# A change to a kernel

A Trainium2 kernel in raw Bass. Each change is traced through the code before it is run; then its result is given, and at the end why.

## The inputs

The reference program's inputs, by name, type and shape:

~~~text
x: float32 [4096, 128]
adj: float32 [4096, 4096]
L0_gnn_kernel: float32 [128, 128]
L0_gnn_bias: float32 [128]
L0_gnn_beta: float32 [4096]
L1_gnn_H_v: float32 [128, 1]
L2_gnn_W: float32 [128, 256]
L2_gnn_b: float32 [128]
L3_gnn_Wq: float32 [128, 128]
L3_gnn_bq: float32 [128]
L3_gnn_Wk: float32 [128, 128]
L3_gnn_bk: float32 [128]
L3_gnn_Wv: float32 [128, 128]
L3_gnn_bv: float32 [128]
L3_gnn_Ws: float32 [128, 128]
L3_gnn_bs: float32 [128]
L3_gnn_Wb: float32 [384, 1]
~~~

## The kernel

This version passes the check below. Parts that the changes do not touch are left out, as marked.

~~~python
from contextlib import ExitStack
import numpy as np
import concourse.bass as bass
from concourse import mybir
F32 = mybir.dt.float32
BF16 = mybir.dt.bfloat16
ALU = mybir.AluOpType
ACT = mybir.ActivationFunctionType
AX = mybir.AxisListType
P = 128
N = 4096
T = N // P
NB = 8
BW = N // NB
TB = BW // P
NQ = 4
MQ = T // NQ
H = 4
C = P // H
PW = 2 * P
NP = N // PW
EPS = 1e-5
NEG = -1e30
SCALE = float(np.float32(1.0) / np.float32(np.sqrt(C)))
def build(nc, x, adj, adj_blocks, k0, b0, beta, hv, w2, b2, wq, bq, wkvs, bkvs, wb, out, kv_table):
    ctx = ExitStack()
    with ctx:
        def sb(name, shape, dt=F32):
            return ctx.enter_context(nc.sbuf_tensor(name, shape, dt))
        def sem(name):
            return ctx.enter_context(nc.semaphore(name))
# ... lines 32 to 37 left out
        ident = sb("ident", [P, P])
        ones = sb("ones", [P, P])
        zeros = sb("zeros", [P, P])
# ... lines 41 to 53 left out
        h_t = sb("h_t", [P, 2, P])
        hT = sb("hT", [P, 2, P])
        aggT = sb("aggT", [P, BW])
        work = sb("work", [P, 30 * 1024])
        ring = work[:, 0:4 * 4096].rearrange("p (q m n) -> p q m n", q=NQ, m=MQ)
        selfterm = work[:, 16384:20480].rearrange("p (t f) -> p t f", t=T)
        degp = work[:, 20480:22528].rearrange("p (q n) -> p q n", q=NQ)
# ... lines 61 to 70 left out
        den = work[:, 23556:23558]
        rden = work[:, 23558:23560]
        xnew = work[:, 23680:23808]
        S = work[:, 0:16384].rearrange("p (j h m) -> p j h m", j=NP, h=H)
        vstore = work[:, 16384:20480].rearrange("p (j c f) -> p j c f", j=NP, c=2)
        qT = work[:, 20480:24576]
        kvg = work[:, 24576:25088].rearrange("p (c f) -> p c f", c=2)
        mrow = work[:, 25088:25344]
        mneg = work[:, 25344:25600]
        kT = work[:, 25600:25856]
        qz = work[:, 25856:26368].rearrange("p (h n) -> p h n", h=H)
# ... lines 82 to 91 left out
        xr = h_sb
        ps = ctx.enter_context(nc.psum_tensor("ps", [P, 8, 512], F32))
        ld = sem("ld")
        cst = sem("cst")
        chain = sem("chain")
        block = ctx.enter_context(nc.Block())
        stat_done = [sem(f"stat_done{k}") for k in range(4)]
# ... lines 99 to 107 left out
        slot_full = {k: [sem(f"slot_full{k}_{q}") for q in range(NQ)] for k in (0, 2)}
        slot_used = {k: [sem(f"slot_used{k}_{q}") for q in range(NQ)] for k in (0, 2)}
        slot_summed = [sem(f"slot_summed{q}") for q in range(NQ)]
# ... lines 111 to 125 left out
        kv_stored = [sem("kv_stored0"), sem("kv_stored1")]
        qz_ready = sem("qz_ready")
        g_full = sem("g_full")
        kT_done = sem("kT_done")
        kT_out = sem("kT_out")
        v_kept = sem("v_kept")
        m_used = sem("m_used")
# ... lines 133 to 136 left out
        sum_used = sem("sum_used")
# ... lines 138 to 144 left out
        o_done = sem("o_done")
        o_used = sem("o_used")
# ... lines 147 to 149 left out
        fin_out = sem("fin_out")
        primed = [agg_out[0], agg_out[2], up_used[0], up_used[2], up_done[0], up_done[2], deg_done, kT_done,
                  kT_out, v_kept, m_used, s_done, s_out, eT_done, sum_used, pv3_pair, eT_act, eT_dve, oT_out,
                  o_done, o_used]
        link_ln = [sem(f"link_ln{k}") for k in range(4)]
        link_x = sem("link_x")
        link_up = {k: sem(f"link_up{k}") for k in (0, 2)}
# ... lines 157 to 162 left out
        NLD = 16
        def wait(eng, s, value):
            if isinstance(value, int) and value <= 0:
                return
            eng.wait_ge(s, value)
        def settle(eng):
            eng.nop(nofuse=True)
        def each_tile(eng, body, n=T):
            body(0, 0)
            body(1, 1)
            with eng.Fori(1, n // 2) as i:
                body(2 * i, 0)
                body(2 * i + 1, 1)
        class Link:
            def __init__(self, dve, s, per, turn=0):
                self.dve, self.s, self.per, self.base, self.n = dve, s, per, per * turn, 0
            def __call__(self, ins):
# ... lines 180 to 184 left out
            def end(self):
                assert self.n == self.per, self.n
        @block.sync
        def _(sp):
# ... lines 189 to 197 left out
            for j, (w, b) in enumerate(zip(wkvs, bkvs)):
                sp.dma_start(wkvs_sb[:, j * P:(j + 1) * P], w).then_inc(ld, 16)
                sp.dma_start(bkvs_bc[:, j * P:(j + 1) * P],
                             b.rearrange("(a f) -> a f", a=1).to_broadcast([P, P])).then_inc(ld, 16)
            def stream(k):
                for q in range(NQ):
                    if k == 2:
                        sp.wait_ge(pv_used, T)
                    sp.dma_start(ring[:, q, :, :], adj_blocks[q, :, :]
                                 .rearrange("p (m n) -> p m n", m=MQ)).then_inc(slot_full[k][q], 16)
                with sp.Fori(1, NB) as nb:
                    for q in range(NQ):
                        sp.wait_ge(slot_used[k][q] if q < NQ - 1 else agg_done[k], nb)
                        if k == 0:
                            sp.wait_ge(slot_summed[q], nb)
                        sp.dma_start(ring[:, q, :, :], adj_blocks[bass.ds(nb * NQ + q, 1), :, :]
                                     .rearrange("a p (m n) -> p (a m) n", m=MQ)).then_inc(slot_full[k][q], 16)
            stream(0)
            sp.wait_ge(up_used[0], 1 + NB)
            for b in range(2):
                sp.dma_start(rows[:, b, :], adj[b * P:(b + 1) * P, :]).then_inc(row_full[b], 16)
            with sp.Fori(1, T // 2) as i:
                for b in range(2):
                    sp.wait_ge(prod_ready, 2 * i + b - 1)
                    sp.wait_ge(neg_ready, 2 * i + b - 1)
                    sp.dma_start(rows[:, b, :], adj[bass.ds((2 * i + b) * P, P), :]).then_inc(row_full[b], 16)
            stream(2)
            with sp.Fori(0, T // 2) as i:
                for b in range(2):
                    sp.wait_ge(post_done[3], 2 * i + b + 1)
                    sp.dma_start(kv_table[bass.ds((2 * i + b) * P, P), :], kvrow[:, b, :]).then_inc(kv_stored[b], 16)
            for b in range(2):
                sp.wait_ge(kv_stored[b], 16 * (T // 2))
            def load_pairs(t):
                with sp.Fori(0, NP) as j:
                    g = t * NP + j
                    sp.wait_ge(kT_done, 1 + g)
                    sp.wait_ge(v_kept, 1 + g)
                    sp.wait_ge(m_used, 1 + g)
                    sp.dma_start(kvg[:, :, :], kv_table[bass.ds(j * PW, PW), :]
                                 .rearrange("(c p) f -> p c f", p=P)).then_inc(g_full, 16)
                    sp.dma_start(mrow[:, :], adj[bass.ds(t * P, P), bass.ds(j * PW, PW)]).then_inc(g_full, 16)
            def store(t):
                sp.wait_ge(fin_ready, t + 1)
                sp.dma_start(out[bass.ds(t * P, P), :], x_sb[:, t, :]).then_inc(fin_out, 16)
            load_pairs(0)
            with sp.Fori(1, T) as t:
                load_pairs(t)
                store(t - 1)
            store(T - 1)
            sp.wait_ge(fin_out, 16 * T)
        @block.gpsimd
        def _(pool):
            for s in primed:
                pool.sem_inc(s, 1)
            nc.gpsimd.memset(ident[:, :], 0.0).then_inc(cst, 1)
            nc.gpsimd.memset(ones[:, :], 1.0).then_inc(cst, 1)
            nc.gpsimd.memset(zeros[:, :], 0.0).then_inc(cst, 1)
            nc.gpsimd.memset(hmask[:, :], 1.0).then_inc(cst, 1)
            pool.wait_ge(cst, 4)
            nc.gpsimd.affine_select(out=ident[:, :], in_=ident[:, :], compare_op=ALU.not_equal, fill=1.0,
                                    base=0, pattern=[[-1, P]], channel_multiplier=1).then_inc(cst, 1)
            nc.gpsimd.affine_select(out=hmask[:, :], in_=hmask[:, :], compare_op=ALU.is_ge, fill=0.0,
                                    base=0, pattern=[[-C, H]], channel_multiplier=1).then_inc(cst, 1)
            pool.wait_ge(cst, 6)
            nc.gpsimd.affine_select(out=hmask[:, :], in_=hmask[:, :], compare_op=ALU.is_ge, fill=0.0,
                                    base=C - 1, pattern=[[C, H]], channel_multiplier=-1).then_inc(cst, 1)
            pool.wait_ge(post_done[1], T)
            def product(t, b):
                pool.wait_ge(row_full[b], 16 * ((t - b) // 2 + 1) if isinstance(t, int) else 8 * (t - b) + 16)
                wait(pool, pT_done, 8 * (t - 1))
                nc.gpsimd.tensor_tensor(logit[:, b, :], rows[:, b, :], score[:, :], ALU.mult).then_inc(prod_ready, 1)
            each_tile(pool, product)
            with pool.Fori(0, T) as t:
                with pool.Fori(0, NP) as j:
                    g = t * NP + j
                    pool.wait_ge(g_full, 32 * g + 32)
                    nc.gpsimd.tensor_copy(vstore[:, bass.ds(j, 1), :, :].rearrange("p a c f -> p (a c) f"),
                                          kvg[:, :, P:2 * P]).then_inc(v_kept, 1)
                pool.wait_ge(v_kept, 1 + t * NP + NP)
                settle(pool)
                with pool.Fori(0, NP) as j:
                    g = t * NP + j
                    pool.wait_ge(pv3_pair, 1 + g)
                    nc.gpsimd.tensor_copy(vs[:, :, :], vstore[:, bass.ds(j, 1), :, :]
                                          .rearrange("p a c f -> p (a c) f")).then_inc(vs_ready, 1)
        @block.scalar
        def _(act):
            def normalise(k):
                act.wait_ge(var_ready[k], 1)
                nc.scalar.activation(lnw[:, 3, :], lnw[:, 2, :], ACT.Sqrt).then_inc(std_ready[k], 1)
                act.wait_ge(ln_ready[k], 1)
                def relu(t, b):
                    wait(act, tr_done[k], t - 1)
                    if k < 3:
                        wait(act, ht_copied[k], t - 1)
                    nc.scalar.activation(h_t[:, b, :], x_sb[:, t, :], ACT.Relu, bias=nmean[:, bass.ds(t, 1)],
                                         scale=rstd[:, bass.ds(t, 1)]).then_inc(ht_ready[k], 1)
                each_tile(act, relu)
            def aggregate(k):
                with act.Fori(0, NB) as nb:
                    act.wait_ge(agg_done[k], nb + 1)
                    act.wait_ge(up_done[k], 1 + nb)
                    nc.scalar.activation(aggT[:, :], ps[:, 0, :], ACT.Copy).then_inc(agg_out[k], 1)
# ... lines 302 to 327 left out
            normalise(2)
            aggregate(2)
            normalise(3)
            with act.Fori(0, T) as t:
                with act.Fori(0, NP) as j:
                    g = t * NP + j
                    act.wait_ge(kT_done, g + 2)
                    act.wait_ge(s_done, 1 + 2 * g)
                    nc.scalar.activation(kT[:, :], ps[:, 0, 0:PW], ACT.Copy).then_inc(kT_out, 1)
                act.wait_ge(max_ready, t + 1)
                with act.Fori(0, NP) as j:
                    g = t * NP + j
                    act.wait_ge(eT_done, 1 + 2 * g)
                    act.wait_ge(sum_used, 1 + g)
                    for h in range(H):
                        ins = nc.scalar.activation(e[:, h, :], S[:, bass.ds(j, 1), h, :].rearrange("p a m -> p (a m)"),
# ... lines 344 to 356 left out
        def _(dve):
            dve.wait_ge(ld, 16 * NLD)
            dve.wait_ge(cst, 7)
            nc.vector.tensor_scalar(hvb[:, :], ones[:, :], hv_sb[:, 0:1], None, ALU.mult).then_inc(hvb_ready, 1)
            def row_stats(k, nb):
                for j in range(TB):
                    ins = nc.vector.bn_stats(stats[:, TB * nb + j, :], x_sb[:, TB * nb + j, :])
                ins.then_inc(stat_done[k], 1)
            def moments(k, count):
                dve.wait_ge(stat_done[k], count)
                link = Link(dve, link_ln[k], 8)
                a, d, v, sd = (lnw[:, n, :] for n in range(4))
                me, mo, ve, vo = (stats[:, :, n] for n in (1, 4, 2, 5))
                link(nc.vector.tensor_tensor(d, me, mo, ALU.subtract))
                link(nc.vector.tensor_tensor(a, ve, vo, ALU.add))
                link(nc.vector.tensor_tensor(d, d, d, ALU.mult))
                link(nc.vector.tensor_scalar(a, a, 1.0 / P, EPS, ALU.mult, ALU.add))
                link(nc.vector.scalar_tensor_tensor(v, d, 0.25, a, ALU.mult, ALU.add))
                nc.vector.tensor_tensor(a, me, mo, ALU.add).then_inc(var_ready[k], 1)
                dve.wait_ge(var_ready[k], 1)
                dve.wait_ge(std_ready[k], 1)
                link(nc.vector.reciprocal(rstd[:, :], sd))
                link(nc.vector.scalar_tensor_tensor(nmean[:, :], a, -0.5, rstd[:, :], ALU.mult, ALU.mult))
                link(nc.vector.tensor_copy(lnw[:, 1, :], rstd[:, :]))
                link.end()
                nc.vector.tensor_copy(lnw[:, 0, :], nmean[:, :]).then_inc(ln_ready[k], 1)
            def node_terms(k):
                def tile(t, b):
                    dve.wait_ge(ht_ready[k], t + 1)
                    if k < 3:
                        nc.vector.tensor_copy(h_sb[:, t, :], h_t[:, b, :]).then_inc(ht_copied[k], 1)
                    dve.wait_ge(tr_done[k], t + 1)
                    wait(dve, proj_done[k], t - 1)
                    nc.vector.tensor_copy(hT[:, b, :], ps[:, b, 0:P]).then_inc(hT_ready[k], 1)
                    dve.wait_ge(proj_done[k], t + 1)
                    got = ps[:, 2 + b, 0:P]
                    if k == 0:
                        ins = nc.vector.tensor_scalar(selfterm[:, t, :], got, beta_sb[:, bass.ds(t, 1)], None, ALU.mult)
                    elif k == 1:
                        ins = nc.vector.tensor_copy(score[:, bass.ds(t * P, P)], got)
                    elif k == 2:
                        ins = nc.vector.tensor_tensor(selfterm[:, t, :], got, b2_bc[:, :], ALU.add)
                    else:
                        if not isinstance(t, int):
                            dve.wait_ge(kv_stored[b], 8 * (t - b))
                        nc.vector.tensor_tensor(kvrow[:, b, :], ps[:, 2 + b, 0:2 * P], bkvs_bc[:, 0:2 * P], ALU.add)
                        nc.vector.tensor_tensor(xr[:, t, :], ps[:, 2 + b, 2 * P:3 * P], bkvs_bc[:, 2 * P:3 * P], ALU.add)
                        ins = nc.vector.tensor_scalar(qT[:, bass.ds(t * P, P)], ps[:, 4 + b, 0:P], bq_sb[:, 0:1],
                                                      None, ALU.add)
                    ins.then_inc(post_done[k], 1)
                each_tile(dve, tile)
            def update(k):
                with dve.Fori(0, NB) as nb:
                    link = Link(dve, link_up[k], 5 if k == 0 else 2, nb)
                    xs = x_sb[:, bass.ds(nb * TB, TB), :]
                    own = selfterm[:, bass.ds(nb * TB, TB), :]
                    got = ps[:, 1, :].rearrange("p (t f) -> p t f", t=TB)
                    if k == 0:
                        for q in range(NQ):
                            dve.wait_ge(slot_full[k][q], 16 * nb + 16)
                            if q == 0:
                                dve.wait_ge(deg_done, 1 + nb)
                            nc.vector.tensor_reduce(degp[:, q, :], ring[:, q, :, :].rearrange("p m n -> p n m"),
                                                    AX.X, ALU.add).then_inc(slot_summed[q], 1)
                        dve.wait_ge(deg_done, nb + 2)
                        link(nc.vector.tensor_tensor(inv, ps[:, 6, 0:TB], beta_sb[:, bass.ds(nb * TB, TB)], ALU.add))
                        link(nc.vector.reciprocal(inv, inv))
                        dve.wait_ge(up_done[k], nb + 2)
                        nc.vector.tensor_tensor(upd, got, own, ALU.add).then_inc(up_used[k], 1)
                        dve.wait_ge(up_used[k], nb + 2)
                        link(nc.vector.tensor_tensor(upd2, upd, inv.rearrange("p (t a) -> p t a", a=1)
# ... lines 428 to 441 left out
            moments(0, NB)
            node_terms(0)
            update(0)
            moments(1, NB)
            node_terms(1)
            def mask_and_max(t, b):
                dve.wait_ge(row_full[b], 16 * (t // 2) + 16 if isinstance(t, int) else 8 * (t - b) + 16)
                nc.vector.tensor_scalar(neg, rows[:, b, :], 0.0, NEG, ALU.is_equal, ALU.mult).then_inc(neg_ready, 1)
                dve.wait_ge(neg_ready, t + 1)
                dve.wait_ge(prod_ready, t + 1)
# ... lines 452 to 484 left out
            some, rl = sm[:, 20:24], sm[:, 24:28]
            z = [sm[:, 38:39], sm[:, 39:40], sm[:, 40:41]]
            ez, nb_ = sm[:, 41:42], sm[:, 42:43]
            with dve.Fori(0, T) as t:
                link = Link(dve, link_3s, 14, t)
                nc.vector.memset(rmax, -3.0e38)
                nc.vector.memset(total, 0.0)
                nc.vector.tensor_tensor(qz[:, :, :], qT[:, bass.ds(t * P, P)].rearrange("p (a n) -> p a n", a=1)
                                        .to_broadcast([P, H, P]), hmask[:, :].rearrange("p (h a) -> p h a", a=1)
                                        .to_broadcast([P, H, P]), ALU.mult).then_inc(qz_ready, 1)
                dve.wait_ge(qz_ready, t + 1)
                settle(dve)
                with dve.Fori(0, NP) as j:
                    g = t * NP + j
                    step = Link(dve, link_3a, 2, g)
                    dve.wait_ge(g_full, 32 * g + 32)
                    nc.vector.tensor_scalar(mneg[:, :], mrow[:, :], 0.0, NEG, ALU.is_equal, ALU.mult).then_inc(m_used, 1)
                    dve.wait_ge(m_used, g + 2)
                    for f in range(2):
                        dve.wait_ge(s_done, 2 * g + f + 2)
# ... lines 505 to 513 left out
                    step.end()
                nc.vector.tensor_scalar(nmax, rmax, -SCALE, None, ALU.mult).then_inc(max_ready, 1)
                link(nc.vector.tensor_scalar(some, rmax, 0.5 * NEG, None, ALU.is_gt))
                with dve.Fori(0, NP) as j:
                    g = t * NP + j
                    dve.wait_ge(ex_ready, g + 1)
                    nc.vector.tensor_tensor(total, total, part, ALU.add).then_inc(sum_used, 1)
                    dve.wait_ge(eT_done, 1 + 2 * g + 2)
                    dve.wait_ge(pv3_pair, 1 + g)
                    nc.vector.tensor_copy(eT[:, 1, :, :], ps[:, 4, :].rearrange("p (h n) -> p h n", h=H)).then_inc(eT_dve, 1)
                dve.wait_ge(sum_used, 1 + t * NP + NP)
                link(nc.vector.reciprocal(rl, total))
                link(nc.vector.tensor_tensor(rl, rl, some, ALU.mult))
                link(nc.vector.tensor_copy(fin[:, :], xr[:, t, :]))
                dve.wait_ge(o_done, t + 2)
                nc.vector.tensor_tensor(o[:, :].rearrange("p (c h) -> p h c", h=H),
                                        ps[:, 6, 0:P].rearrange("p (h c) -> p h c", h=H),
# ... lines 531 to 552 left out
        def _(pe):
            mm = nc.tensor.matmul
            pe.wait_ge(cst, 7)
            pe.wait_ge(ld, 16 * NLD)
            pe.wait_ge(hvb_ready, 1)
            def project(k):
                def tile(t, b):
                    pe.wait_ge(ht_ready[k], t + 1)
                    wait(pe, hT_ready[k], t - 1)
                    nc.tensor.transpose(ps[:, b, 0:P], h_t[:, b, :], ident[:, :]).then_inc(tr_done[k], 1)
                    pe.wait_ge(hT_ready[k], t + 1)
                    wait(pe, post_done[k], t - 1)
                    got = ps[:, 2 + b, 0:P]
                    if k == 0:
                        ins = mm(got, hT[:, b, :], k0_sb[:, :], start=True, stop=True)
                    elif k == 1:
                        ins = mm(got, hvb[:, :], hT[:, b, :], start=True, stop=True)
                    elif k == 2:
                        ins = mm(got, hT[:, b, :], w2_sb[:, 0, :], start=True, stop=True)
                    else:
                        mm(ps[:, 2 + b, 0:3 * P], hT[:, b, :], wkvs_sb[:, :], start=True, stop=True)
                        ins = mm(ps[:, 4 + b, 0:P], wq_sb[:, :], hT[:, b, :], start=True, stop=True)
                    ins.then_inc(proj_done[k], 1)
                each_tile(pe, tile)
            def aggregate(k):
                pe.wait_ge(ht_copied[k], T)
                pe.wait_ge(post_done[k], T)
                with pe.Fori(0, NB) as nb:
                    pe.wait_ge(agg_out[k], 1 + nb)
                    for q in range(NQ):
                        pe.wait_ge(slot_full[k][q], 16 * nb + 16)
# ... lines 584 to 587 left out
                            ins.then_inc(slot_used[k][q], 1)
                    ins.then_inc(agg_done[k], 1)
                    pe.wait_ge(up_used[k], 1 + nb)
                    if k == 0:
                        for q in range(NQ):
                            pe.wait_ge(slot_summed[q], nb + 1)
                        for j in range(TB):
                            for q in range(NQ):
# ... lines 596 to 631 left out
            project(2)
            aggregate(2)
            project(3)
            with pe.Fori(0, T) as t:
                pe.wait_ge(qz_ready, t + 1)
                settle(pe)
                with pe.Fori(0, NP) as j:
                    g = t * NP + j
                    pe.wait_ge(g_full, 32 * g + 32)
                    pe.wait_ge(kT_out, 1 + g)
                    for c in range(2):
                        ins = nc.tensor.transpose(ps[:, 0, c * P:(c + 1) * P], kvg[:, c, 0:P], ident[:, :])
                    ins.then_inc(kT_done, 1)
                    pe.wait_ge(kT_out, g + 2)
                    pe.wait_ge(s_out, 1 + 2 * g)
                    for f in range(2):
                        for u in range(2):
                            ins = mm(ps[:, 1 + f, u * PW:(u + 1) * PW], qz[:, 2 * f + u, :], kT[:, :], start=True, stop=True)
                        ins.then_inc(s_done, 1)
                pe.wait_ge(oT_out, 1 + t)
                mm(ps[:, 5, 0:P], zeros[:, :], ident[:, :], start=True, stop=False)
                with pe.Fori(0, NP) as j:
                    g = t * NP + j
                    pe.wait_ge(ex_ready, g + 1)
                    for c, s in enumerate((eT_act, eT_dve)):
                        pe.wait_ge(s, 1 + g)
# ... lines 658 to 669 left out
                pe.wait_ge(o_used, 1 + t)
                nc.tensor.transpose(ps[:, 6, 0:P], outT[:, :], ident[:, :]).then_inc(o_done, 1)
def kernel(**inputs):
    import concourse.bacc as bacc
    from concourse.bass_utils import run_bass_kernel_spmd
    i = {n: np.asarray(v) for n, v in inputs.items()}
    blocks = np.ascontiguousarray(i["adj"].reshape(NB, BW, NQ, MQ, P).transpose(0, 2, 4, 3, 1)).reshape(NB * NQ, P, MQ * BW)
    arrays = {
        "x": i["x"], "adj": i["adj"], "adj_blocks": blocks,
        "k0": i["L0_gnn_kernel"], "b0": i["L0_gnn_bias"], "beta": i["L0_gnn_beta"],
        "hv": i["L1_gnn_H_v"], "w2": np.ascontiguousarray(i["L2_gnn_W"].T), "b2": i["L2_gnn_b"],
        "wq": i["L3_gnn_Wq"], "bq": i["L3_gnn_bq"], "wk": i["L3_gnn_Wk"], "bk": i["L3_gnn_bk"],
# ... lines 682 to 685 left out
    a = {n: nc.dram_tensor("in_" + n, v.shape, mybir.dt.from_np(v.dtype), kind="ExternalInput").ap()
         for n, v in arrays.items()}
    out = nc.dram_tensor("out_x", (N, P), F32, kind="ExternalOutput").ap()
    kv_table = nc.dram_tensor("kv_table", (N, 2 * P), F32, kind="Internal").ap()
    build(nc, a["x"], a["adj"], a["adj_blocks"], a["k0"], a["b0"], a["beta"], a["hv"], a["w2"], a["b2"],
          a["wq"], a["bq"], (a["wk"], a["wv"], a["ws"]), (a["bk"], a["bv"], a["bs"]), a["wb"], out, kv_table)
    r = run_bass_kernel_spmd(nc, [{"in_" + n: np.ascontiguousarray(v) for n, v in arrays.items()}], core_ids=[0])
    return r.results[0]["out_x"]
~~~

## The check

Each version is built for the chip and then run in the instruction-level simulator with its race detector on. The run must end, and the outputs must be finite and agree with the reference within bounds. A version can fail by a data race, a semaphore race, a deadlock, NaN or inf, wrong values, a read of memory that it has not written, or a refusal by the build. The simulator fills memory that was never written with NaN and refuses most reads of bytes that still belong to an earlier tile.

## Change 1, to the kernel above

~~~diff
--- before.py
+++ after.py
@@ -4,6 +4,7 @@
 from concourse import mybir
 F32 = mybir.dt.float32
 BF16 = mybir.dt.bfloat16
+I32 = mybir.dt.int32
 ALU = mybir.AluOpType
 ACT = mybir.ActivationFunctionType
 AX = mybir.AxisListType
@@ -19,10 +20,12 @@
 C = P // H
 PW = 2 * P
 NP = N // PW
+NC = N // P
+ZERO_ROW = NB * P * T * TB
 EPS = 1e-5
 NEG = -1e30
 SCALE = float(np.float32(1.0) / np.float32(np.sqrt(C)))
-def build(nc, x, adj, adj_blocks, k0, b0, beta, hv, w2, b2, wq, bq, wkvs, bkvs, wb, out, kv_table):
+def build(nc, x, adj, adj_rows, k0, b0, beta, hv, w2, b2, wq, bq, wkvs, bkvs, wb, out, kv_table):
     ctx = ExitStack()
     with ctx:
         def sb(name, shape, dt=F32):
@@ -54,7 +57,32 @@
         h_t = sb("h_t", [P, 2, P])
         hT = sb("hT", [P, 2, P])
         aggT = sb("aggT", [P, BW])
-        work = sb("work", [P, 30 * 1024])
+        work = sb("work", [P, 30 * 1024 + 512])
+        tri = sb("tri", [P, P], BF16)
+        ones_b = sb("ones_b", [P, P], BF16)
+        iota_s = sb("iota_s", [P, P, T], BF16)
+        iota_c = sb("iota_c", [P, NC, T], BF16)
+        iota_m = sb("iota_m", [P, T], BF16)
+        iota_p = sb("iota_p", [P, 1])
+        gate = sb("gate", [P, TB, T])
+        iota_j = sb("iota_j", [P, TB, NP])
+        row0 = sb("row0", [P, T])
+        seen = sb("seen", [P, TB, T])
+        flag = sb("flag", [P, TB, T], BF16)
+        pos = sb("pos", [P, TB, T])
+        run = sb("run", [P, TB, T])
+        stage = sb("stage", [P, 2, 2], I32)
+        posi = sb("posi", [P, TB, T], I32)
+        sloti = sb("sloti", [P, TB, T], I32)
+        slot = sb("slot", [P, TB, T], BF16)
+        chunk = sb("chunk", [P, TB, T], BF16)
+        more = sb("more", [P, TB, NP])
+        pairs = sb("pairs", [P, T])
+        ends = sb("ends", [P, T])
+        bounds = sb("bounds", [P, T + 1], I32)
+        idxf = sb("idxf", [P, 2, NC])
+        node_idx = sb("node_idx", [P, T, NC], I32)
+        adj_idx = sb("adj_idx", [P, T, NC], I32)
         ring = work[:, 0:4 * 4096].rearrange("p (q m n) -> p q m n", q=NQ, m=MQ)
         selfterm = work[:, 16384:20480].rearrange("p (t f) -> p t f", t=T)
         degp = work[:, 20480:22528].rearrange("p (q n) -> p q n", q=NQ)
@@ -71,11 +99,13 @@
         den = work[:, 23556:23558]
         rden = work[:, 23558:23560]
         xnew = work[:, 23680:23808]
+        onehot = work[:, 23560:27656].bitcast(BF16).rearrange("p (b s m) -> p b s m", b=2, s=P)
+        coded = work[:, 27656:30728].bitcast(BF16).rearrange("p (b v c m) -> p b v c m", b=2, v=3, c=NC)
         S = work[:, 0:16384].rearrange("p (j h m) -> p j h m", j=NP, h=H)
         vstore = work[:, 16384:20480].rearrange("p (j c f) -> p j c f", j=NP, c=2)
         qT = work[:, 20480:24576]
         kvg = work[:, 24576:25088].rearrange("p (c f) -> p c f", c=2)
-        mrow = work[:, 25088:25344]
+        ag = work[:, 25088:25344].rearrange("p (c n) -> p c n", c=2)
         mneg = work[:, 25344:25600]
         kT = work[:, 25600:25856]
         qz = work[:, 25856:26368].rearrange("p (h n) -> p h n", h=H)
@@ -92,6 +122,22 @@
         xr = h_sb
         ps = ctx.enter_context(nc.psum_tensor("ps", [P, 8, 512], F32))
         ld = sem("ld")
+        iotas = sem("iotas")
+        seen_done = sem("seen_done")
+        flag_ready = sem("flag_ready")
+        place_done = sem("place_done")
+        place_read = sem("place_read")
+        coded_ready = sem("coded_ready")
+        list_done = sem("list_done")
+        list_read = sem("list_read")
+        lists_ready = sem("lists_ready")
+        link_i = sem("link_i")
+        link_t = sem("link_t")
+        link_l = sem("link_l")
+        more_done = sem("more_done")
+        pads = sem("pads")
+        staged = [sem("staged0"), sem("staged1")]
+        agT_done = sem("agT_done")
         cst = sem("cst")
         chain = sem("chain")
         block = ctx.enter_context(nc.Block())
@@ -150,7 +196,8 @@
         fin_out = sem("fin_out")
         primed = [agg_out[0], agg_out[2], up_used[0], up_used[2], up_done[0], up_done[2], deg_done, kT_done,
                   kT_out, v_kept, m_used, s_done, s_out, eT_done, sum_used, pv3_pair, eT_act, eT_dve, oT_out,
-                  o_done, o_used]
+                  o_done, o_used, agT_done, place_read, list_read, list_read, list_done,
+                  list_done]
         link_ln = [sem(f"link_ln{k}") for k in range(4)]
         link_x = sem("link_x")
         link_up = {k: sem(f"link_up{k}") for k in (0, 2)}
@@ -173,6 +220,13 @@
             with eng.Fori(1, n // 2) as i:
                 body(2 * i, 0)
                 body(2 * i + 1, 1)
+        def tile_pairs(eng, t):
+            first = eng.value_load(bounds[0:1, bass.ds(t, 1)], min_val=0, max_val=T * NP - 1)
+            end = eng.value_load(bounds[0:1, bass.ds(t + 1, 1)], min_val=1, max_val=T * NP)
+            return first, end
+        def within(g, first):
+            return nc.s_assert_within(g - first, 0, NP - 1,
+                                      skip_runtime_bounds_check_because="a tile has at most N neighbours")
         class Link:
             def __init__(self, dve, s, per, turn=0):
                 self.dve, self.s, self.per, self.base, self.n = dve, s, per, per * turn, 0
@@ -199,19 +253,20 @@
                 sp.dma_start(wkvs_sb[:, j * P:(j + 1) * P], w).then_inc(ld, 16)
                 sp.dma_start(bkvs_bc[:, j * P:(j + 1) * P],
                              b.rearrange("(a f) -> a f", a=1).to_broadcast([P, P])).then_inc(ld, 16)
+            def block_rows(nb, q):
+                return adj_rows[bass.ds(nb * (P * T * TB), P * T * TB), :].rearrange(
+                    "(p m t) n -> p m (t n)", p=P, m=T)[:, q * MQ:(q + 1) * MQ, :]
             def stream(k):
                 for q in range(NQ):
                     if k == 2:
                         sp.wait_ge(pv_used, T)
-                    sp.dma_start(ring[:, q, :, :], adj_blocks[q, :, :]
-                                 .rearrange("p (m n) -> p m n", m=MQ)).then_inc(slot_full[k][q], 16)
+                    sp.dma_start(ring[:, q, :, :], block_rows(0, q)).then_inc(slot_full[k][q], 16)
                 with sp.Fori(1, NB) as nb:
                     for q in range(NQ):
                         sp.wait_ge(slot_used[k][q] if q < NQ - 1 else agg_done[k], nb)
                         if k == 0:
                             sp.wait_ge(slot_summed[q], nb)
-                        sp.dma_start(ring[:, q, :, :], adj_blocks[bass.ds(nb * NQ + q, 1), :, :]
-                                     .rearrange("a p (m n) -> p (a m) n", m=MQ)).then_inc(slot_full[k][q], 16)
+                        sp.dma_start(ring[:, q, :, :], block_rows(nb, q)).then_inc(slot_full[k][q], 16)
             stream(0)
             sp.wait_ge(up_used[0], 1 + NB)
             for b in range(2):
@@ -222,34 +277,35 @@
                     sp.wait_ge(neg_ready, 2 * i + b - 1)
                     sp.dma_start(rows[:, b, :], adj[bass.ds((2 * i + b) * P, P), :]).then_inc(row_full[b], 16)
             stream(2)
+            sp.dma_start(kv_table[N:N + 1, 0:P], zeros[0:1, :]).then_inc(pads, 16)
+            sp.dma_start(kv_table[N:N + 1, P:2 * P], zeros[0:1, :]).then_inc(pads, 16)
             with sp.Fori(0, T // 2) as i:
                 for b in range(2):
                     sp.wait_ge(post_done[3], 2 * i + b + 1)
                     sp.dma_start(kv_table[bass.ds((2 * i + b) * P, P), :], kvrow[:, b, :]).then_inc(kv_stored[b], 16)
-            for b in range(2):
-                sp.wait_ge(kv_stored[b], 16 * (T // 2))
-            def load_pairs(t):
-                with sp.Fori(0, NP) as j:
-                    g = t * NP + j
-                    sp.wait_ge(kT_done, 1 + g)
-                    sp.wait_ge(v_kept, 1 + g)
-                    sp.wait_ge(m_used, 1 + g)
-                    sp.dma_start(kvg[:, :, :], kv_table[bass.ds(j * PW, PW), :]
-                                 .rearrange("(c p) f -> p c f", p=P)).then_inc(g_full, 16)
-                    sp.dma_start(mrow[:, :], adj[bass.ds(t * P, P), bass.ds(j * PW, PW)]).then_inc(g_full, 16)
             def store(t):
                 sp.wait_ge(fin_ready, t + 1)
                 sp.dma_start(out[bass.ds(t * P, P), :], x_sb[:, t, :]).then_inc(fin_out, 16)
-            load_pairs(0)
-            with sp.Fori(1, T) as t:
-                load_pairs(t)
-                store(t - 1)
-            store(T - 1)
+            with sp.Fori(0, T) as t:
+                store(t)
             sp.wait_ge(fin_out, 16 * T)
         @block.gpsimd
         def _(pool):
             for s in primed:
                 pool.sem_inc(s, 1)
+            nc.gpsimd.iota(iota_s[:, :, :], [[1, P], [0, T]], 0, 0, True).then_inc(iotas, 1)
+            nc.gpsimd.iota(iota_c[:, :, :], [[1, NC], [0, T]], 0, 0, True).then_inc(iotas, 1)
+            nc.gpsimd.iota(iota_m[:, :], [[1, T]], 0, 0, True).then_inc(iotas, 1)
+            nc.gpsimd.iota(iota_p[:, :], [[1, 1]], 0, 1, True).then_inc(iotas, 1)
+            nc.gpsimd.iota(iota_j[:, :, :], [[0, TB], [PW, NP]], 0, 0, True).then_inc(iotas, 1)
+            nc.gpsimd.iota(row0[:, :], [[P * T * TB, NB], [1, TB]], -ZERO_ROW, 0, True).then_inc(iotas, 1)
+            nc.gpsimd.memset(ones_b[:, :], 1.0).then_inc(iotas, 1)
+            nc.gpsimd.memset(tri[:, :], 1.0).then_inc(iotas, 1)
+            nc.gpsimd.memset(gate[:, :, :], 1.0).then_inc(iotas, 1)
+            pool.wait_ge(iotas, 9)
+            nc.gpsimd.memset(gate[:, :, 0:1], 0.0).then_inc(iotas, 1)
+            nc.gpsimd.affine_select(out=tri[:, :], in_=tri[:, :], compare_op=ALU.is_gt, fill=0.0,
+                                    base=0, pattern=[[1, P]], channel_multiplier=-1).then_inc(iotas, 1)
             nc.gpsimd.memset(ident[:, :], 0.0).then_inc(cst, 1)
             nc.gpsimd.memset(ones[:, :], 1.0).then_inc(cst, 1)
             nc.gpsimd.memset(zeros[:, :], 0.0).then_inc(cst, 1)
@@ -268,16 +324,35 @@
                 wait(pool, pT_done, 8 * (t - 1))
                 nc.gpsimd.tensor_tensor(logit[:, b, :], rows[:, b, :], score[:, :], ALU.mult).then_inc(prod_ready, 1)
             each_tile(pool, product)
+            pool.wait_ge(pads, 32)
+            pool.wait_ge(lists_ready, 1)
+            for b in range(2):
+                pool.wait_ge(kv_stored[b], 16 * (T // 2))
             with pool.Fori(0, T) as t:
-                with pool.Fori(0, NP) as j:
-                    g = t * NP + j
-                    pool.wait_ge(g_full, 32 * g + 32)
+                first, end = tile_pairs(pool, t)
+                with pool.Fori(first, end) as g:
+                    j = within(g, first)
+                    pool.wait_ge(kT_done, 1 + g)
+                    pool.wait_ge(agT_done, 1 + g)
+                    for c in range(2):
+                        nc.gpsimd.tensor_copy(stage[:, c, 0:1], node_idx[:, bass.ds(t, 1), bass.ds(2 * j + c, 1)]
+                                              .rearrange("p a c -> p (a c)"))
+                        nc.gpsimd.tensor_copy(stage[:, c, 1:2], adj_idx[:, bass.ds(t, 1), bass.ds(2 * j + c, 1)]
+                                              .rearrange("p a c -> p (a c)")).then_inc(staged[c], 1)
+                        pool.wait_ge(staged[c], g + 1)
+                        settle(pool)
+                        nc.gpsimd.indirect_dma_start(
+                            out=kvg[:, c, :], out_offset=None, in_=kv_table,
+                            in_offset=bass.IndirectOffsetOnAxis(ap=stage[:, c, 0:1], axis=0)).then_inc(g_full, 16)
+                        nc.gpsimd.indirect_dma_start(
+                            out=ag[:, c, :], out_offset=None, in_=adj_rows,
+                            in_offset=bass.IndirectOffsetOnAxis(ap=stage[:, c, 1:2], axis=0)).then_inc(g_full, 16)
+                    pool.wait_ge(g_full, 64 * g + 64)
                     nc.gpsimd.tensor_copy(vstore[:, bass.ds(j, 1), :, :].rearrange("p a c f -> p (a c) f"),
                                           kvg[:, :, P:2 * P]).then_inc(v_kept, 1)
-                pool.wait_ge(v_kept, 1 + t * NP + NP)
-                settle(pool)
-                with pool.Fori(0, NP) as j:
-                    g = t * NP + j
+                    pool.wait_ge(v_kept, g + 2)
+                with pool.Fori(first, end) as g:
+                    j = within(g, first)
                     pool.wait_ge(pv3_pair, 1 + g)
                     nc.gpsimd.tensor_copy(vs[:, :, :], vstore[:, bass.ds(j, 1), :, :]
                                           .rearrange("p a c f -> p (a c) f")).then_inc(vs_ready, 1)
@@ -328,15 +403,17 @@
             normalise(2)
             aggregate(2)
             normalise(3)
+            act.wait_ge(lists_ready, 1)
             with act.Fori(0, T) as t:
-                with act.Fori(0, NP) as j:
-                    g = t * NP + j
+                first, end = tile_pairs(act, t)
+                with act.Fori(first, end) as g:
+                    j = within(g, first)
                     act.wait_ge(kT_done, g + 2)
                     act.wait_ge(s_done, 1 + 2 * g)
                     nc.scalar.activation(kT[:, :], ps[:, 0, 0:PW], ACT.Copy).then_inc(kT_out, 1)
                 act.wait_ge(max_ready, t + 1)
-                with act.Fori(0, NP) as j:
-                    g = t * NP + j
+                with act.Fori(first, end) as g:
+                    j = within(g, first)
                     act.wait_ge(eT_done, 1 + 2 * g)
                     act.wait_ge(sum_used, 1 + g)
                     for h in range(H):
@@ -357,6 +434,7 @@
         def _(dve):
             dve.wait_ge(ld, 16 * NLD)
             dve.wait_ge(cst, 7)
+            dve.wait_ge(iotas, 11)
             nc.vector.tensor_scalar(hvb[:, :], ones[:, :], hv_sb[:, 0:1], None, ALU.mult).then_inc(hvb_ready, 1)
             def row_stats(k, nb):
                 for j in range(TB):
@@ -405,6 +483,71 @@
                                                       None, ALU.add)
                     ins.then_inc(post_done[k], 1)
                 each_tile(dve, tile)
+            def place(nb):
+                link = Link(dve, link_i, 9, nb)
+                nc.vector.tensor_scalar(flag[:, :, :], seen[:, :, :], 0.0, None, ALU.not_equal).then_inc(flag_ready, 1)
+                dve.wait_ge(place_done, nb + 1)
+                before, of_tile = (ps[:, 6, 128 * n + 128:128 * n + 256] for n in range(2))
+                flat = (lambda a: a[:, :, :].rearrange("p t m -> p (t m)"))
+                link(nc.vector.tensor_tensor_scan(flat(run), flat(gate), of_tile, 0.0, ALU.mult, ALU.add))
+                link(nc.vector.tensor_tensor(flat(pos), flat(run), of_tile, ALU.subtract))
+                nc.vector.tensor_tensor(flat(pos), flat(pos), before, ALU.add).then_inc(place_read, 1)
+                dve.wait_ge(place_read, nb + 2)
+                link(nc.vector.scalar_tensor_tensor(flat(pos), flat(flag), -2.0 * N, flat(pos), ALU.mult, ALU.add))
+                link(nc.vector.tensor_scalar(flat(posi), flat(pos), 2.0 * N, None, ALU.add))
+                link(nc.vector.tensor_scalar(flat(sloti), flat(posi), P - 1, None, ALU.bitwise_and))
+                link(nc.vector.tensor_copy(flat(slot), flat(sloti)))
+                link(nc.vector.tensor_scalar(flat(sloti), flat(posi), 7, None, ALU.logical_shift_right))
+                link(nc.vector.tensor_copy(flat(chunk), flat(sloti)))
+                link(nc.vector.tensor_tensor(more[:, :, :], run[:, :, T - 1:T].to_broadcast([P, TB, NP]),
+                                             iota_j[:, :, :], ALU.is_gt))
+                nc.vector.tensor_reduce(ends[:, 0:TB], more[:, :, :], AX.X, ALU.add).then_inc(more_done, 1)
+                dve.wait_ge(more_done, 2 * nb + 1)
+                nc.vector.tensor_scalar(pairs[:, bass.ds(nb * TB, TB)], ends[:, 0:TB], 1.0, None,
+                                        ALU.max).then_inc(more_done, 1)
+                link.end()
+            def code(nb, j):
+                b = j % 2
+                n = nb * TB + j
+                dve.wait_ge(list_done, n + 1)
+                nc.vector.tensor_tensor(onehot[:, b, :, :], iota_s[:, :, :], slot[:, j:j + 1, :]
+                                        .to_broadcast([P, P, T]), ALU.is_equal)
+                nc.vector.tensor_tensor(coded[:, b, 2, :, :], iota_c[:, :, :], chunk[:, j:j + 1, :]
+                                        .to_broadcast([P, NC, T]), ALU.is_equal).then_inc(link_t, 1)
+                dve.wait_ge(link_t, n + 1)
+                nc.vector.tensor_tensor(coded[:, b, 0, :, :], coded[:, b, 2, :, :], iota_m[:, :]
+                                        .rearrange("p (a m) -> p a m", a=1).to_broadcast([P, NC, T]), ALU.mult)
+                nc.vector.tensor_scalar(coded[:, b, 1, :, :], coded[:, b, 2, :, :], iota_p[:, 0:1], None,
+                                        ALU.mult).then_inc(coded_ready, 1)
+            def lists(nb, j):
+                n = nb * TB + j
+                link = Link(dve, link_l, 4, n)
+                dve.wait_ge(list_read, n + 2)
+                dve.wait_ge(list_done, n + 3)
+                got = ps[:, 7 if j % 2 else 3, 0:3 * NC].rearrange("p (v c) -> p v c", v=3)
+                link(nc.vector.tensor_scalar(idxf[:, 0, :], got[:, 2, :], -float(N), float(N), ALU.mult, ALU.add))
+                link(nc.vector.scalar_tensor_tensor(idxf[:, 0, :], got[:, 0, :], float(P), idxf[:, 0, :], ALU.mult, ALU.add))
+                link(nc.vector.tensor_scalar(idxf[:, 1, :], got[:, 2, :], row0[:, bass.ds(n, 1)], float(ZERO_ROW),
+                                             ALU.mult, ALU.add))
+                link(nc.vector.scalar_tensor_tensor(idxf[:, 1, :], got[:, 0, :], float(TB), idxf[:, 1, :], ALU.mult, ALU.add))
+                nc.vector.tensor_tensor(node_idx[:, n, :], idxf[:, 0, :], got[:, 1, :], ALU.add)
+                nc.vector.scalar_tensor_tensor(adj_idx[:, n, :], got[:, 1, :], float(T * TB), idxf[:, 1, :], ALU.mult,
+                                               ALU.add).then_inc(list_read, 1)
+                link.end()
+            def find_neighbours(nb):
+                place(nb)
+                code(nb, 0)
+                code(nb, 1)
+                for j in range(TB):
+                    lists(nb, j)
+                    if j + 2 < TB:
+                        code(nb, j + 2)
+            def number_pairs():
+                dve.wait_ge(more_done, 2 * NB)
+                nc.vector.memset(bounds[:, 0:1], 0.0)
+                nc.vector.tensor_tensor_scan(ends[:, :], ones[:, 0:T], pairs[:, :], 0.0, ALU.mult, ALU.add).then_inc(more_done, 1)
+                dve.wait_ge(more_done, 2 * NB + 1)
+                nc.vector.tensor_copy(bounds[:, 1:T + 1], ends[:, :]).then_inc(lists_ready, 1)
             def update(k):
                 with dve.Fori(0, NB) as nb:
                     link = Link(dve, link_up[k], 5 if k == 0 else 2, nb)
@@ -417,7 +560,14 @@
                             if q == 0:
                                 dve.wait_ge(deg_done, 1 + nb)
                             nc.vector.tensor_reduce(degp[:, q, :], ring[:, q, :, :].rearrange("p m n -> p n m"),
-                                                    AX.X, ALU.add).then_inc(slot_summed[q], 1)
+                                                    AX.X, ALU.add)
+                            nc.vector.tensor_reduce(
+                                seen[:, :, q * MQ:(q + 1) * MQ].rearrange("p t m -> p m t"),
+                                ring[:, q, :, :].rearrange("p m (t n) -> p m t n", t=TB), AX.X, ALU.max,
+                                apply_absolute_value=True).then_inc(slot_summed[q], 1)
+                        for q in range(NQ):
+                            dve.wait_ge(slot_summed[q], nb + 1)
+                        find_neighbours(nb)
                         dve.wait_ge(deg_done, nb + 2)
                         link(nc.vector.tensor_tensor(inv, ps[:, 6, 0:TB], beta_sb[:, bass.ds(nb * TB, TB)], ALU.add))
                         link(nc.vector.reciprocal(inv, inv))
@@ -442,6 +592,7 @@
             moments(0, NB)
             node_terms(0)
             update(0)
+            number_pairs()
             moments(1, NB)
             node_terms(1)
             def mask_and_max(t, b):
@@ -485,7 +636,9 @@
             some, rl = sm[:, 20:24], sm[:, 24:28]
             z = [sm[:, 38:39], sm[:, 39:40], sm[:, 40:41]]
             ez, nb_ = sm[:, 41:42], sm[:, 42:43]
+            dve.wait_ge(lists_ready, 1)
             with dve.Fori(0, T) as t:
+                first, end = tile_pairs(dve, t)
                 link = Link(dve, link_3s, 14, t)
                 nc.vector.memset(rmax, -3.0e38)
                 nc.vector.memset(total, 0.0)
@@ -494,11 +647,11 @@
                                         .to_broadcast([P, H, P]), ALU.mult).then_inc(qz_ready, 1)
                 dve.wait_ge(qz_ready, t + 1)
                 settle(dve)
-                with dve.Fori(0, NP) as j:
-                    g = t * NP + j
+                with dve.Fori(first, end) as g:
+                    j = within(g, first)
                     step = Link(dve, link_3a, 2, g)
-                    dve.wait_ge(g_full, 32 * g + 32)
-                    nc.vector.tensor_scalar(mneg[:, :], mrow[:, :], 0.0, NEG, ALU.is_equal, ALU.mult).then_inc(m_used, 1)
+                    dve.wait_ge(agT_done, g + 2)
+                    nc.vector.tensor_scalar(mneg[:, :], ps[:, 7, 0:PW], 0.0, NEG, ALU.is_equal, ALU.mult).then_inc(m_used, 1)
                     dve.wait_ge(m_used, g + 2)
                     for f in range(2):
                         dve.wait_ge(s_done, 2 * g + f + 2)
@@ -514,14 +667,14 @@
                     step.end()
                 nc.vector.tensor_scalar(nmax, rmax, -SCALE, None, ALU.mult).then_inc(max_ready, 1)
                 link(nc.vector.tensor_scalar(some, rmax, 0.5 * NEG, None, ALU.is_gt))
-                with dve.Fori(0, NP) as j:
-                    g = t * NP + j
+                with dve.Fori(first, end) as g:
+                    j = within(g, first)
                     dve.wait_ge(ex_ready, g + 1)
                     nc.vector.tensor_tensor(total, total, part, ALU.add).then_inc(sum_used, 1)
                     dve.wait_ge(eT_done, 1 + 2 * g + 2)
                     dve.wait_ge(pv3_pair, 1 + g)
                     nc.vector.tensor_copy(eT[:, 1, :, :], ps[:, 4, :].rearrange("p (h n) -> p h n", h=H)).then_inc(eT_dve, 1)
-                dve.wait_ge(sum_used, 1 + t * NP + NP)
+                dve.wait_ge(sum_used, 1 + end)
                 link(nc.vector.reciprocal(rl, total))
                 link(nc.vector.tensor_tensor(rl, rl, some, ALU.mult))
                 link(nc.vector.tensor_copy(fin[:, :], xr[:, t, :]))
@@ -553,6 +706,7 @@
         def _(pe):
             mm = nc.tensor.matmul
             pe.wait_ge(cst, 7)
+            pe.wait_ge(iotas, 11)
             pe.wait_ge(ld, 16 * NLD)
             pe.wait_ge(hvb_ready, 1)
             def project(k):
@@ -574,6 +728,20 @@
                         ins = mm(ps[:, 4 + b, 0:P], wq_sb[:, :], hT[:, b, :], start=True, stop=True)
                     ins.then_inc(proj_done[k], 1)
                 each_tile(pe, tile)
+            def find_neighbours(nb):
+                pe.wait_ge(flag_ready, nb + 1)
+                pe.wait_ge(place_read, nb + 1)
+                flags = flag[:, :, :].rearrange("p t m -> p (t m)")
+                mm(ps[:, 6, 128:256], tri[:, :], flags, start=True, stop=True)
+                mm(ps[:, 6, 256:384], ones_b[:, :], flags, start=True, stop=True).then_inc(place_done, 1)
+                for j in range(TB):
+                    n = nb * TB + j
+                    pe.wait_ge(coded_ready, n + 1)
+                    pe.wait_ge(list_read, n + 1)
+                    for m in range(T):
+                        ins = mm(ps[:, 7 if j % 2 else 3, 0:3 * NC], onehot[:, j % 2, :, m],
+                                 coded[:, j % 2, :, :, m].rearrange("p v c -> p (v c)"), start=(m == 0), stop=(m == T - 1))
+                    ins.then_inc(list_done, 1)
             def aggregate(k):
                 pe.wait_ge(ht_copied[k], T)
                 pe.wait_ge(post_done[k], T)
@@ -588,6 +756,8 @@
                             ins.then_inc(slot_used[k][q], 1)
                     ins.then_inc(agg_done[k], 1)
                     pe.wait_ge(up_used[k], 1 + nb)
+                    if k == 0:
+                        find_neighbours(nb)
                     if k == 0:
                         for q in range(NQ):
                             pe.wait_ge(slot_summed[q], nb + 1)
@@ -632,16 +802,22 @@
             project(2)
             aggregate(2)
             project(3)
+            pe.wait_ge(lists_ready, 1)
             with pe.Fori(0, T) as t:
+                first, end = tile_pairs(pe, t)
                 pe.wait_ge(qz_ready, t + 1)
                 settle(pe)
-                with pe.Fori(0, NP) as j:
-                    g = t * NP + j
-                    pe.wait_ge(g_full, 32 * g + 32)
+                with pe.Fori(first, end) as g:
+                    j = within(g, first)
+                    pe.wait_ge(g_full, 64 * g + 64)
                     pe.wait_ge(kT_out, 1 + g)
                     for c in range(2):
                         ins = nc.tensor.transpose(ps[:, 0, c * P:(c + 1) * P], kvg[:, c, 0:P], ident[:, :])
                     ins.then_inc(kT_done, 1)
+                    pe.wait_ge(m_used, 1 + g)
+                    for c in range(2):
+                        ins = nc.tensor.transpose(ps[:, 7, c * P:(c + 1) * P], ag[:, c, :], ident[:, :])
+                    ins.then_inc(agT_done, 1)
                     pe.wait_ge(kT_out, g + 2)
                     pe.wait_ge(s_out, 1 + 2 * g)
                     for f in range(2):
@@ -650,8 +826,8 @@
                         ins.then_inc(s_done, 1)
                 pe.wait_ge(oT_out, 1 + t)
                 mm(ps[:, 5, 0:P], zeros[:, :], ident[:, :], start=True, stop=False)
-                with pe.Fori(0, NP) as j:
-                    g = t * NP + j
+                with pe.Fori(first, end) as g:
+                    j = within(g, first)
                     pe.wait_ge(ex_ready, g + 1)
                     for c, s in enumerate((eT_act, eT_dve)):
                         pe.wait_ge(s, 1 + g)
@@ -673,9 +849,10 @@
     import concourse.bacc as bacc
     from concourse.bass_utils import run_bass_kernel_spmd
     i = {n: np.asarray(v) for n, v in inputs.items()}
-    blocks = np.ascontiguousarray(i["adj"].reshape(NB, BW, NQ, MQ, P).transpose(0, 2, 4, 3, 1)).reshape(NB * NQ, P, MQ * BW)
+    blocks = i["adj"].reshape(NB, TB, P, T, P).transpose(0, 4, 3, 1, 2).reshape(ZERO_ROW, P)
+    blocks = np.concatenate([blocks, np.zeros((P, P), blocks.dtype)])
     arrays = {
-        "x": i["x"], "adj": i["adj"], "adj_blocks": blocks,
+        "x": i["x"], "adj": i["adj"], "adj_rows": blocks,
         "k0": i["L0_gnn_kernel"], "b0": i["L0_gnn_bias"], "beta": i["L0_gnn_beta"],
         "hv": i["L1_gnn_H_v"], "w2": np.ascontiguousarray(i["L2_gnn_W"].T), "b2": i["L2_gnn_b"],
         "wq": i["L3_gnn_Wq"], "bq": i["L3_gnn_bq"], "wk": i["L3_gnn_Wk"], "bk": i["L3_gnn_bk"],
@@ -686,8 +863,8 @@
     a = {n: nc.dram_tensor("in_" + n, v.shape, mybir.dt.from_np(v.dtype), kind="ExternalInput").ap()
          for n, v in arrays.items()}
     out = nc.dram_tensor("out_x", (N, P), F32, kind="ExternalOutput").ap()
-    kv_table = nc.dram_tensor("kv_table", (N, 2 * P), F32, kind="Internal").ap()
-    build(nc, a["x"], a["adj"], a["adj_blocks"], a["k0"], a["b0"], a["beta"], a["hv"], a["w2"], a["b2"],
+    kv_table = nc.dram_tensor("kv_table", (N + 1, 2 * P), F32, kind="Internal").ap()
+    build(nc, a["x"], a["adj"], a["adj_rows"], a["k0"], a["b0"], a["beta"], a["hv"], a["w2"], a["b2"],
           a["wq"], a["bq"], (a["wk"], a["wv"], a["ws"]), (a["bk"], a["bv"], a["bs"]), a["wb"], out, kv_table)
     r = run_bass_kernel_spmd(nc, [{"in_" + n: np.ascontiguousarray(v) for n, v in arrays.items()}], core_ids=[0])
     return r.results[0]["out_x"]
~~~

### Trace

**1. The hunks, in order.**
- Constants `I32`, `NC` = 32, `ZERO_ROW` = 8·128·32·4 = 131072. `adj_blocks` becomes `adj_rows`.
- `work` grows by 512 floats. New index buffers appear, with views `onehot` (23560:27656) and `coded` (27656:30728). `ag` replaces `mrow`.
- New semaphores. `agT_done` and `place_read` are primed once, `list_read` and `list_done` twice.
- `tile_pairs` gives runtime loop bounds, and `within` gives the pair index j = g - first.
- SP: the ring loads use `block_rows`, pad row N is written, and the pair loads go.
- Pool: iotas, then gathers by `indirect_dma_start`; `settle(pool)` before the `vs` loop goes.
- ACT, DVE, PE: loops over `first..end`. DVE gets `seen`, `place`, `code`, `lists`, `number_pairs`. PE gets `find_neighbours` (banks 6, 3, 7) and a mask transpose into bank 7.
- Host: new adjacency layout, and `kv_table` has N+1 rows.

**2. Row layout.** The host array is ordered (nb, p, m, t, n), so the row of neighbour m·128+p in tile nb·4+t is nb·16384 + p·128 + m·4 + t. `"(p m t) n -> p m (t n)"` gives 512 contiguous columns per m. That is the content the old (nb, q, p, m, n) blocks gave. `ring` is unchanged in value.

**3. Views and space.** `onehot` holds 4096 floats = 8192 bf16 = 2·128·32. `coded` holds 3072 floats = 6144 bf16 = 2·3·32·32. The end, 30728, lies under 31232. New bytes per partition are about 26 KB with the growth of `work`. The full total cannot be formed because other allocations are left out. `xnew` and `kvg` overlap `onehot`, but belong to later phases. Their writers follow `update(0)`, and `lists(7,3)` waits for `list_done` 34 = 2+32, so PE has finished reading by then. Buffers on the left-out lines 61 to 70 cannot be checked.

**4. Iota counts.** Six iotas and three memsets meet `wait_ge(iotas, 9)`; the gate column and `tri` make 11. `tri` keeps 1 where i−p > 0, so the product counts flags on earlier partitions. Values 0..127 are exact in bf16. `row0` runs as 16384·nb + t − 131072, exact in fp32.

**5. `place`.** Is `seen` complete when `flag` reads it? `slot_summed[q]` is incremented by the `seen` reduction and waited for at nb+1 for all q. PE needs `flag_ready` nb+1 and `place_read` nb+1. DVE then waits for `place_done` nb+1. The scan resets at m=0 through `gate`, and `run - of_tile` is the exclusive prefix. Absent entries become pos+8192, so chunk ≥ 64 and never equals 0..31. The scan and each later operation take one PSUM tensor input. Nine `link` calls match 9. `__call__` is left out.

**6. Bank 6.** It also carries the degree at 0:TB. PE writes the degree after `find_neighbours`, which waited for `coded_ready`, and that is issued after both reads in `place`. At the next nb, `flag_ready` follows DVE's degree read. Both directions are ordered, and no accumulation group is open across a `start=True` of the other.

**7. Double buffering of lists.** PE at n waits for `list_read` ≥ n+1 with 2 primed, so n−1 lists must be consumed. For n=0 and 1 it passes; n=2 needs list 0, whose bank 3 it reuses; n=31 needs list 29. `code` at n waits for `list_done` ≥ n+1, meaning n−1 finished: the group n−2 that read the same half is done. `lists` at n waits for n+3, so group n is done. For nb=0, DVE runs code 0, code 1, lists 0, code 2, lists 1, code 3: no cycle. Could the primes be confused with real increments? Pool issues them before the iotas, and both PE and DVE wait for `iotas` 11.

**8. Bank 3 and its neighbours.** `project(0)` used bank 3, and `aggregate` waits for `post_done[0]` T. `project(1)` writes it only after `ht_ready[1]`, behind `moments(1)`, which follows all list reads. Closed.

**9. Index values.** Present: node = m·128+p; adjacency = row0 + 131072 + 4m + 128p. Absent: N and 131072. Both lie inside 4097 and 131200 rows, and the latter row is zero, so a pad gets `NEG`. `lists` has four links for 4. `coded` 0 and 1 follow the `link_t` n+1 wait.

**10. Bounds.** `pairs` = max(1, ceil(total/256)) ≤ 16. `more_done` reaches 16 after NB turns and the scan makes 17, as awaited. `bounds` is written before `lists_ready`; every engine using `value_load` waits for that. With j ≤ 15 the chunk 2j+1 ≤ 31.

**11. Gathers.** Is the pad row written before it is read? SP sends both halves on `pads`, and Pool waits for 32. `zeros` is ready, since SP waited for `up_used[0]` 9, behind DVE's `cst` 7. Pool waits for both `kv_stored` at 256. Each pair makes four DMAs = 64; `64 * g + 64` is the full sum, and nothing later is issued before Pool meets it. `stage` is rewritten only after that same wait. `staged[c]` g+1 comes before the descriptors are generated, which the Trainium skill's GPSIMD page requires between Q7 cores.

**12. Phase 3 handshakes.** g=0: Pool passes the primes `kT_done` and `agT_done`; PE transposes into bank 0, passes `m_used` 1, transposes `ag` into bank 7, and `agT_done` becomes 2. DVE waits for g+2, reads, and raises `m_used` to 2. g=1: Pool needs 2 and 2, so PE's reads of `kvg` and `ag` are done; PE needs `m_used` 2 before rewriting bank 7. DVE no longer waits for `g_full` and needs none, reading only PSUM. The last g has the same form, since g runs on across tiles.

**13. Removed `settle`.** Can the `vs` copy read a `vstore` not yet written? Each trip of the first loop ends in `pool.wait_ge(v_kept, g + 2)`, and prime plus g+1 copies make exactly g+2. The read is covered inside the body. Waits on `v_kept` and `g_full` by SP went with `load_pairs`; Pool now carries them.

**14. Deadlock between tiles.** Pool's second loop at g waits for `pv3_pair` 1+g, i.e. the previous pair's product. PE's second loop needs `vs` and the exps, none of which needs the next tile's gathers. `sum_used` 1+end is prime plus all pairs so far. Left-out lines of `exps`, `weighted` and the output transpose cannot be checked for bank 7 or for old counts.

**15. Weighing.** No printed line gives a fault. An isolated row gets `some` = 0. The riskiest new access is the gather into `kvg`/`ag` over data still read by PE and Pool; it is closed by `pool.wait_ge(agT_done, 1 + g)`, `pool.wait_ge(kT_done, 1 + g)` and the `v_kept` g+2 wait. The remaining doubts are builder handling of the integer shifts and of runtime loop bounds. The forecast is a pass.

Verdict before the run: it passes the check (chance of passing: 77 in 100).

### Result

The version passed the check.

## Why change 1 passed

A near version failed with a data race:

~~~text
PsumBankConflict: PSUM bank conflict (core 0): PE WRITE(ps) and the earlier DVE READ(ps) both use PSUM bank 7, partitions 0-31, and nothing orders them: the earlier instruction is DVE instruction #169 and engine PE is only synchronized with DVE instructions through #168.
Prior Instruction I-1269 : DVE TensorScalarPtr wait:S[list_done]>=R[DVE_tmp_1263] out=[dt.float32@idxf_set:[[64, 128], [1, 32]]] in=[dt.float32@ps_set+3648:[[4096, 128], [1, 32]], -4096, 4096] op0=AluOpType.mult reverse0=False op1=AluOpType.add reverse1=False apply_transpose=False is_tensor_scalar_addr=False is_scalar_tensor_tensor=False is_tensor_tensor_scan=False negate_second_output=False  update:S[link_l]++1
[cut]
~~~

From that version to this one (the hunks that bear on the fault; 4 others are left out):

~~~diff
--- before.py
+++ after.py
@@ -197,5 +197,6 @@
         primed = [agg_out[0], agg_out[2], up_used[0], up_used[2], up_done[0], up_done[2], deg_done, kT_done,
                   kT_out, v_kept, m_used, s_done, s_out, eT_done, sum_used, pv3_pair, eT_act, eT_dve, oT_out,
-                  o_done, o_used, agT_done, place_read, list_read, list_done]
+                  o_done, o_used, agT_done, place_read, list_read, list_read, list_done,
+                  list_done]
         link_ln = [sem(f"link_ln{k}") for k in range(4)]
         link_x = sem("link_x")
@@ -521,6 +523,7 @@
                 n = nb * TB + j
                 link = Link(dve, link_l, 4, n)
-                dve.wait_ge(list_done, n + 2)
-                got = ps[:, 7, j * 96:j * 96 + 96].rearrange("p (v c) -> p v c", v=3)
+                dve.wait_ge(list_read, n + 2)
+                dve.wait_ge(list_done, n + 3)
+                got = ps[:, 7 if j % 2 else 3, 0:3 * NC].rearrange("p (v c) -> p v c", v=3)
                 link(nc.vector.tensor_scalar(idxf[:, 0, :], got[:, 2, :], -float(N), float(N), ALU.mult, ALU.add))
                 link(nc.vector.scalar_tensor_tensor(idxf[:, 0, :], got[:, 0, :], float(P), idxf[:, 0, :], ALU.mult, ALU.add))
@@ -737,8 +738,7 @@
                     n = nb * TB + j
                     pe.wait_ge(coded_ready, n + 1)
-                    if j == 0:
-                        pe.wait_ge(list_read, n + 1)
+                    pe.wait_ge(list_read, n + 1)
                     for m in range(T):
-                        ins = mm(ps[:, 7, j * 96:j * 96 + 96], onehot[:, j % 2, :, m],
+                        ins = mm(ps[:, 7 if j % 2 else 3, 0:3 * NC], onehot[:, j % 2, :, m],
                                  coded[:, j % 2, :, :, m].rearrange("p v c -> p (v c)"), start=(m == 0), stop=(m == T - 1))
                     ins.then_inc(list_done, 1)
~~~

The easiest place to break is the handoff of the list matrices: PE accumulates a group in PSUM while DVE reads an earlier one. The message and the PSUM page give the rule: two engines on one bank and quadrant must be ordered, even at disjoint columns.

Here `got` and the matmul output use `ps[:, 7 if j % 2 else 3, 0:3 * NC]`, and PE waits `pe.wait_ge(list_read, n + 1)` before every group. With `list_read` primed twice, group n starts only after n-1 lists are read, lists 0 to n-2. List n-1 may still be read, but in the other bank.

The near version put all four groups in bank 7 at `j * 96` and waited for `list_read` only at `j == 0`. Its message shows the DVE read at `ps_set+3648` = 7·512 + 64, which is `got[:, 2, :]` of j = 0. It is the first instruction of `lists`, which in the order of this version comes right after `code(nb, 1)`; the near version's `find_neighbours` is not printed. PE is ordered only through #168, likely by `coded_ready` from that `code`, so the PE write is likely group 1; the message does not name it. `idxf` and the gathers have their own waits, and the near run does not test them.

On a chip. No chip run of this version is shown, and a pass in the simulator leaves that open.

The trace in hindsight. The forecast was right. Step 7 decided it: two banks, two primes and the `list_read` wait at every group, with its counts correct. Step 5 is false in "each later operation take one PSUM tensor input": only the scan and the two operations after it do, and the rest take none. Step 6 is false in "both reads in `place`": bank 6 is read three times there, `of_tile` twice and `before` once; the ordering still holds. Step 13 is false in "Waits on v_kept and g_full by SP": `load_pairs` waited for `kT_done`, `v_kept` and `m_used`, and only incremented `g_full`; the conclusion on `vstore` still holds. Step 15's doubt over integer shifts and runtime bounds is settled for the build and simulator only. Steps 3, 5 and 14 touch left-out lines (buffers, `__call__`, `exps`, `weighted`), which they mark as unchecked.

To carry over. When matmul groups are handed to DVE through PSUM in a pipeline, check for each group that every read still open is in another bank, counting the primes in the wait; disjoint columns of one bank do not separate the engines.
